# Order of feed-forward units and attention steps within each pipeline slot on one engine, with a matching adjustment to the step schedule

A Trainium2 kernel in raw Bass, reviewed for correctness before it was run.

## The reference

~~~python
import numpy as np
import jax
import jax.numpy as jnp
def _softmax(x, axis=-1):
    return jax.nn.softmax(x, axis=axis)
def _gelu(x):
    return jax.nn.gelu(x, approximate=True)
def _silu(x):
    return jax.nn.silu(x)
def _sigmoid(x):
    return jax.nn.sigmoid(x)
def _layernorm(x, axis=-1, eps=1e-05):
    m = jnp.mean(x, axis=axis, keepdims=True)
    v = jnp.var(x, axis=axis, keepdims=True)
    return (x - m) / jnp.sqrt(v + eps)
def _scatter_add(tgt, idx, src, axis=0):
    return tgt.at[idx].add(src)
def _segment_sum(src, seg, n):
    return jax.ops.segment_sum(src, seg, n)
kernel_name = 'mk_metaformer_d1_conv_nhwc512_r4_25d84a'
def setup_inputs(seed: int=0):
    np.random.seed(seed)
    _w = jnp.asarray
    def _rec_inputs():
        import jax
        import jax.numpy as jnp
        _gk = jax.random.key(seed)
        x = -0.0001538 + 1 * jax.random.normal(jax.random.fold_in(_gk, 1), (16, 16, 48, 128), jnp.float32)
        return x
    x = _rec_inputs()
    def _L0_conv_setup():
        import jax, jax.numpy as jnp
        import numpy as np
        import math
        H = 8
        MAX_POS = 48
        MAX_PART = 16
        def _rel_bias(table, L, max_len):
            b = table[max_len - L:max_len + L - 1]
            idx = jnp.arange(L)
            rel = idx[None, :] - idx[:, None] + (L - 1)
            return jnp.transpose(b[rel], (2, 0, 1))
        key = jax.random.key(seed)
        ks = jax.random.split(key, 7)
        B, N, T, C = (16, 16, 48, 128)
        s = 0.02
        return {'x': jax.random.normal(ks[0], (B, N, T, C), jnp.float32), 'Wq': jax.random.normal(ks[1], (C, C), jnp.float32) * s, 'Wk': jax.random.normal(ks[2], (C, C), jnp.float32) * s, 'Wv': jax.random.normal(ks[3], (C, C), jnp.float32) * s, 'Wo': jax.random.normal(ks[4], (C, C), jnp.float32) * s, 'rel_pos_bias': jax.random.normal(ks[5], (2 * MAX_POS - 1, H), jnp.float32) * s, 'particle_rel_pos_bias': jax.random.normal(ks[6], (2 * MAX_PART - 1, H), jnp.float32) * s}
    _L0_conv_all = _L0_conv_setup()
    _L0_conv_in = {k: v for k, v in _L0_conv_all.items() if k in ('Wq', 'Wk', 'Wv', 'Wo', 'rel_pos_bias', 'particle_rel_pos_bias')}
    del _L0_conv_all
    def _L0_ffn_setup():
        import jax, jax.numpy as jnp
        import numpy as np
        K = 2
        key = jax.random.key(seed)
        ks = jax.random.split(key, 6)
        B, T, d, E, dff = (2, 512, 128, 8, 512)
        x = jax.random.normal(ks[0], (B, T, d), dtype=jnp.float32)
        Wg = jax.random.normal(ks[1], (d, E), dtype=jnp.float32) * 0.02
        W1 = jax.random.normal(ks[2], (E, d, dff), dtype=jnp.float32) * 0.02
        b1 = jnp.zeros((E, dff), dtype=jnp.float32)
        W2 = jax.random.normal(ks[3], (E, dff, d), dtype=jnp.float32) * 0.02
        b2 = jnp.zeros((E, d), dtype=jnp.float32)
        return {'x': x, 'Wg': Wg, 'W1': W1, 'b1': b1, 'W2': W2, 'b2': b2}
    _L0_ffn_all = _L0_ffn_setup()
    _L0_ffn_in = {k: v for k, v in _L0_ffn_all.items() if k in ('Wg', 'W1', 'b1', 'W2', 'b2')}
    del _L0_ffn_all
    return {'x': x, 'L0_conv_Wq': _L0_conv_in['Wq'], 'L0_conv_Wk': _L0_conv_in['Wk'], 'L0_conv_Wv': _L0_conv_in['Wv'], 'L0_conv_Wo': _L0_conv_in['Wo'], 'L0_conv_rel_pos_bias': _L0_conv_in['rel_pos_bias'], 'L0_conv_particle_rel_pos_bias': _L0_conv_in['particle_rel_pos_bias'], 'L0_ffn_Wg': _L0_ffn_in['Wg'], 'L0_ffn_W1': _L0_ffn_in['W1'], 'L0_ffn_b1': _L0_ffn_in['b1'], 'L0_ffn_W2': _L0_ffn_in['W2'], 'L0_ffn_b2': _L0_ffn_in['b2']}
def reference(x, L0_conv_Wq, L0_conv_Wk, L0_conv_Wv, L0_conv_Wo, L0_conv_rel_pos_bias, L0_conv_particle_rel_pos_bias, L0_ffn_Wg, L0_ffn_W1, L0_ffn_b1, L0_ffn_W2, L0_ffn_b2):
    import jax
    import jax.numpy as jnp
    def _L0_conv_ref(x, Wq, Wk, Wv, Wo, rel_pos_bias, particle_rel_pos_bias):
        import jax, jax.numpy as jnp
        import numpy as np
        import math
        H = 8
        MAX_POS = 48
        MAX_PART = 16
        def _rel_bias(table, L, max_len):
            b = table[max_len - L:max_len + L - 1]
            idx = jnp.arange(L)
            rel = idx[None, :] - idx[:, None] + (L - 1)
            return jnp.transpose(b[rel], (2, 0, 1))
        B, N, T, C = x.shape
        hd = C // H
        L = N * T
        xf = x.reshape(B, L, C)
        q = (xf @ Wq).reshape(B, L, H, hd).transpose(0, 2, 1, 3)
        k = (xf @ Wk).reshape(B, L, H, hd).transpose(0, 2, 1, 3)
        v = (xf @ Wv).reshape(B, L, H, hd).transpose(0, 2, 1, 3)
        att = jnp.einsum('bhqd,bhkd->bhqk', q, k) * (1.0 / math.sqrt(hd))
        att = att.reshape(B, H, N, T, N, T)
        bias_t = _rel_bias(rel_pos_bias, T, MAX_POS).reshape(1, H, 1, T, 1, T)
        bias_p = _rel_bias(particle_rel_pos_bias, N, MAX_PART).reshape(1, H, N, 1, N, 1)
        att = att + bias_t + bias_p
        causal = jnp.tril(jnp.ones((T, T), dtype=bool))
        att = jnp.where(causal[None, None, None, :, None, :], att, -jnp.inf)
        att = jax.nn.softmax(att.reshape(B, H, L, L), axis=-1)
        y = att @ v
        y = y.transpose(0, 2, 1, 3).reshape(B, L, C) @ Wo
        return y.reshape(B, N, T, C)
    def _L0_ffn_ref(x, Wg, W1, b1, W2, b2):
        import jax, jax.numpy as jnp
        import numpy as np
        K = 2
        logits = jnp.einsum('btd,de->bte', x, Wg)
        probs = jax.nn.softmax(logits, axis=-1)
        top_p, _top_i = jax.lax.top_k(probs, K)
        top_p = top_p / jnp.sum(top_p, axis=-1, keepdims=True)
        b2_sum = jnp.sum(b2, axis=0)
        out = jnp.zeros_like(x)
        for i in range(K):
            w_in = x * top_p[..., i:i + 1]
            h = jax.nn.gelu(jnp.einsum('btd,edf->ebtf', w_in, W1) + b1[:, None, None, :], approximate=False)
            out = out + jnp.einsum('ebtf,efd->btd', h, W2) + b2_sum
        return out
    def _gn(v, G=32, eps=1e-05):
        B_, H_, W_, C_ = v.shape
        g = v.reshape(B_, H_, W_, G, C_ // G)
        m = jnp.mean(g, axis=(1, 2, 4), keepdims=True)
        s = jnp.var(g, axis=(1, 2, 4), keepdims=True)
        return ((g - m) / jnp.sqrt(s + eps)).reshape(v.shape)
    def _ln_c(v, eps=1e-06):
        m = jnp.mean(v, axis=-1, keepdims=True)
        s = jnp.var(v, axis=-1, keepdims=True)
        return (v - m) / jnp.sqrt(s + eps)
    def _ln_t(v, eps=1e-05):
        m = jnp.mean(v, axis=-1, keepdims=True)
        s = jnp.var(v, axis=-1, keepdims=True)
        return (v - m) / jnp.sqrt(s + eps)
    def _to_tokens(v):
        B_, H_, W_, C_ = v.shape
        return v.reshape(B_, H_ * W_, C_)
    def _from_tokens(t, like):
        return t.reshape(like.shape)
    x = x + _L0_conv_ref(_ln_c(x), L0_conv_Wq, L0_conv_Wk, L0_conv_Wv, L0_conv_Wo, L0_conv_rel_pos_bias, L0_conv_particle_rel_pos_bias)
    t = _to_tokens(x)
    t = t + _L0_ffn_ref(_ln_t(t), L0_ffn_Wg, L0_ffn_W1, L0_ffn_b1, L0_ffn_W2, L0_ffn_b2)
    x = _from_tokens(t, x)
    return x
_drawn_inputs = setup_inputs
def setup_inputs(seed=0):
    import zlib
    import numpy as np
    out = dict(_drawn_inputs(seed))
    spreads = {'L0_ffn_b1': (0.0, 0.1), 'L0_ffn_b2': (0.0, 0.1)}
    factors = {'L0_conv_Wq': 8.0,
     'L0_conv_Wk': 8.0,
     'L0_conv_Wv': 8.0,
     'L0_conv_Wo': 8.0,
     'L0_conv_rel_pos_bias': 8.0,
     'L0_conv_particle_rel_pos_bias': 8.0,
     'L0_ffn_Wg': 8.0}
    for name, (base, spread) in spreads.items():
        noise = np.random.default_rng([zlib.crc32(name.encode()), seed]).standard_normal(out[name].shape)
        drawn = base * np.exp(spread * noise) if base else spread * noise
        out[name] = jnp.asarray(drawn.astype(out[name].dtype))
    for name, factor in factors.items():
        out[name] = (out[name] * factor).astype(out[name].dtype)
    return out
~~~

## The kernel before

This version passed the check below.

Parts that the change does not touch are left out, as marked.

~~~python
from contextlib import ExitStack
import concourse.bass as bass
from concourse import mybir
F32 = mybir.dt.float32
F32R = mybir.dt.float32r
BF16 = mybir.dt.bfloat16
I32 = mybir.dt.int32
ALU = mybir.AluOpType
ACT = mybir.ActivationFunctionType
AX = mybir.AxisListType
P = 128
BATCHES, PARTS, TIMES, C = 16, 16, 48, 128
HEADS, HD = 8, 16
TOK = PARTS * TIMES
TPT = P // PARTS
TILES = TOK // P
GH = 4
GROUPS = HEADS // GH
EXPERTS, DFF = 8, 512
FT = DFF // P
UNITS_PER_CHUNK = EXPERTS * FT
CHUNKS = 2
CT = TOK // CHUNKS
HT = TILES // CHUNKS
UNITS = CHUNKS * UNITS_PER_CHUNK
LAG = 4
NHS = 4
QCOLS = 512
ZW = 2688
DIVC = 256
NEG = -1e30
LN_EPS = (1e-6, 1e-5)
RSQRT_SEED = 1597463007.0
NEWTON = 3
Z_AT = {(0, 0): 0, (1, 0): 512, (2, 0): 896, (4, 1): 1152, (3, 0): 1408, (5, 1): 1536,
        (3, 1): 1664, (2, 1): 1920, (1, 1): 2176, (0, 1): 2432}
def attention_plan():
    plan = [(-5, "stats", 0), (-4, "seed", 0), (-4, "root", (0, 0)), (-3, "root", (0, 1)), (-3, "root", (0, 2)),
            (-2, "scale", (0, 0)), (-1, "scale", (0, 1))]
    plan += [(1, "turn", 0), (3, "query", 0), (3, "key", 0), (4, "value", 0)]
    plan += [(4, "stack", (0, hh)) for hh in range(GH)]
    plan += [(9 + n, "maxima", (0, n // 3, n % 3)) for n in range(12)]
    plan += [(22, "rows", 0)]
    for hh in range(GH):
        plan += [(26, "scores", (0, hh, n)) for n in range(3)] + [(26, "stack", (1, hh))]
    plan += [(27, "mix", (0, 0)), (28, "mix", (0, 1))]
    late = [(30 + n, "divide", (0, n)) for n in range(3)] + [(31 + 3 * n // 4, "maxima", (1, n // 3, n % 3)) for n in range(12)]
    plan += sorted(late, key=lambda step: step[0])
    plan += [(41, "rows", 1)]
    plan += [(44, "scores", (1, n // 3, n % 3)) for n in range(12)]
    plan += [(45, "mix", (1, 0)), (46, "mix", (1, 1))]
    plan += [(47 + n, "divide", (1, n)) for n in range(3)]
    plan += [(51, "project", 0), (51, "load", 1), (51, "stats", 1), (52, "seed", 1), (52, "root", (1, 0)), (53, "root", (1, 1)),
             (53, "root", (1, 2)), (54, "scale", (1, 0)), (54, "scale", (1, 1))]
    plan += [(56, "turn", 1), (57, "gate", 0), (58, "weigh", 0), (60, "split", 0), (61, "split", 1)]
    return plan
PLAN = attention_plan()
WIDE_STEPS = ("turn", "query", "key", "value", "maxima", "rows", "scores", "divide", "project", "split")
NARROW_STEPS = ("mix", "gate")
WIDE = {(s, a): n for n, (s, a) in enumerate([(s, a) for _, s, a in PLAN if s in WIDE_STEPS])}
NARROW = {(s, a): n for n, (s, a) in enumerate([(s, a) for _, s, a in PLAN if s in NARROW_STEPS])}
assert len(WIDE) % 2 == 0
WPB = len(WIDE) // 2
NPB = len(NARROW)
VCHAIN = 2 * (5 + 3 * NEWTON) + 2 * TOK // DIVC + 7
NH1 = 4
class Round:
    def __init__(self, eng, b):
        self.eng, self.b, self.base = eng, b, {}
    def at(self, per, n):
        if isinstance(self.b, int):
            return per * self.b + n
        if per not in self.base:
            self.base[per] = self.eng.snap(self.b * per)
        return self.base[per] + n
def window(ap, offset, dims):
    return bass.AP(ap.tensor, ap.offset + offset, [list(ap.ap[0])] + [list(d) for d in dims])
def build(nc, x, Wq, Wk, Wv, Wo, time_bias, part_bias, Wg, W1, b1, W2, b2, out):
    with ExitStack() as ctx:
        def sb(name, shape, dt=F32):
            return ctx.enter_context(nc.sbuf_tensor(name, shape, dt))
        def ps(name, shape):
            return ctx.enter_context(nc.psum_tensor(name, shape, F32))
        def sem(name):
            return ctx.enter_context(nc.semaphore(name))
        w1_hi = sb("w1_hi", [P, EXPERTS, DFF], F32R)
        w1_lo = sb("w1_lo", [P, EXPERTS, DFF], F32R)
        w2 = sb("w2", [P, EXPERTS * FT, C])
        b1_col = sb("b1_col", [P, EXPERTS * FT])
        b2_row = sb("b2_row", [P, C])
        wqkv = sb("wqkv", [P, 3, C])
        wo_pad = sb("wo_pad", [P, GROUPS, C])
        wg = sb("wg", [P, EXPERTS])
        ident = sb("ident", [P, P])
        spread = sb("spread", [P, P])
        bias_rows = sb("bias_rows", [P, GH, TOK], F32R)
        key_hot = sb("key_hot", [P, GROUPS, P], F32R)
        query_table = sb("query_table", [P, HEADS, TOK], BF16)
        x_in = sb("x_in", [P, TILES, C])
        xs = sb("xs", [P, TILES, C])
        xn = sb("xn", [P, TILES, C])
        act_t = sb("act_t", [P, TOK])
        halves = sb("halves", [P, 4, TOK])
        mixed = sb("mixed", [P, TOK])
        mixed_n = [act_t, halves[:, 1, :]]
        val = sb("val", [P, TILES, HEADS, 2 * HD])
        qst = sb("qst", [P, GH, TOK], F32R)
        kst = sb("kst", [P, GH, TOK], F32R)
        z = sb("z", [P, GH, ZW])
        maxes = sb("maxes", [P, GH * TILES])
        max_rows = sb("max_rows", [GH * TILES, 2, P])
        stats = act_t[:, 0:TILES * 6].rearrange("p (i s) -> p i s", s=6)
        moments = sb("moments", [P, TILES, 2])
        ln_v = sb("ln_v", [P, TILES])
        ln_i = sb("ln_i", [P, TILES], I32)
        ln_y = sb("ln_y", [P, TILES])
        ln_t = sb("ln_t", [P, TILES])
        sorted_l, shifted, gate_e = (halves[:, 3, QCOLS + 48 * n:QCOLS + 48 * (n + 1)].rearrange(
            "p (i e) -> p i e", e=EXPERTS) for n in range(3))
        gate_s = sb("gate_s", [P, TILES, 4])
        probs = sb("probs", [P, TILES, 2])
        top = sb("top", [P, TILES, 2])
        ratio = sb("ratio", [P, TILES, 2])
        x0_hi = sb("x0_hi", [P, TOK], F32R)
        x0_lo = sb("x0_lo", [P, TOK], F32R)
        ratio_b = sb("ratio_b", [P, TOK])
        res = sb("res", [P, TILES, C])
        h0 = sb("h0", [P, 2, CT])
        h1 = sb("h1", [P, NH1, CT])
        hsum = sb("hsum", [P, NHS, CT])
        outt = sb("outt", [P, HT, C])
        wide = [ps("wide0", [P, 1024]), ps("wide1", [P, 1024])]
        zps = [ps("zps0", [P, 512]), ps("zps1", [P, 512])]
        acc = ps("acc", [P, 512])
        narrow = ps("narrow", [P, 512])
        w1_stage = z[:, 0, 0:2048], z[:, 1, 0:2048]
        one_hot = z[0:48, 2, 0:128]
        hot_stage = z[0:48, 2, 128:256]
        z_flat = z[:, :, :].rearrange("p g c -> p (g c)")
        raw = [halves[:, :, :], z_flat[:, 6912:6912 + GH * TOK].rearrange("p (h t) -> p h t", h=GH)]
        t_stage = z[0:8, 2, 256:256 + 48 * 8]
        p_stage = z[32:48, 2, 256:256 + 16 * 8]
        b2_stage = z[0:8, 2, 768:896]
        twos = z[0:8, 2, 896:1024]
        b1_stage = z[0:32, 2, 1024:1152]
        rel = z_flat[0:48, 9984:9984 + TOK]
        weights_loaded = sem("weights_loaded")
        w1_loaded = sem("w1_loaded")
        pool_set = sem("pool_set")
        vec_set = sem("vec_set")
        raw_ready = sem("raw_ready")
        raw_masked = sem("raw_masked")
        rel_ready = sem("rel_ready")
        bias_split = sem("bias_split")
        bias_placed = sem("bias_placed")
        table_filled = sem("table_filled")
        table_used = sem("table_used")
        setup_filled = sem("setup_filled")
        setup_done = sem("setup_done")
        act_set = sem("act_set")
        vec_met = sem("vec_met")
        sp_met = sem("sp_met")
        x_loaded = sem("x_loaded")
        vec_chain = sem("vec_chain")
        xn_ready = sem("xn_ready")
        high_ready = sem("high_ready")
        stack_loaded = [sem(f"stack_loaded{n}") for n in range(GH)]
        rows_high = sem("rows_high")
        rows_loaded = sem("rows_loaded")
        wide_filled = [sem("wide_filled0"), sem("wide_filled1")]
        wide_free = [sem("wide_free0"), sem("wide_free1")]
        narrow_filled = sem("narrow_filled")
        narrow_free = sem("narrow_free")
        gate_shifted = sem("gate_shifted")
        gate_exped = sem("gate_exped")
        split_high = sem("split_high")
        res_ready = sem("res_ready")
        z_filled = sem("z_filled")
        z1_ready = sem("z1_ready")
        h0_ready = sem("h0_ready")
        h1_ready = sem("h1_ready")
        hsum_ready = sem("hsum_ready")
        hsum_used = sem("hsum_used")
        out_ready = sem("out_ready")
        out_stored = sem("out_stored")
        block = ctx.enter_context(nc.Block())
        def rounds(eng, attention, unit, after):
            first = Round(eng, 0)
            for _, step, a in PLAN:
                attention(first, step, a)
            for slot, step, a in PLAN:
                if slot < 0:
                    attention(Round(eng, 1), step, a)
            for m in range(LAG):
                unit(first, m)
            def slots(this, following, ahead):
                for k in range(UNITS):
                    for slot, step, a in PLAN if following else ():
                        if slot == k:
                            attention(following, step, a)
                    for slot, step, a in PLAN if following else ():
                        if slot + UNITS == k:
                            attention(ahead, step, a)
                    if k + LAG < UNITS:
                        unit(this, k + LAG)
                    elif following:
                        unit(following, k + LAG - UNITS)
                    after(this, k)
            with eng.Fori(0, BATCHES - 1) as f:
                slots(Round(eng, f), Round(eng, f + 1), Round(eng, f + 2))
            slots(Round(eng, BATCHES - 1), None, None)
        def wide_at(r, step, a):
            n = WIDE[step, a]
            return n % 2, r.at(WPB, n // 2), r.at(WPB, n // 2 + 1)
        def taken(r, step, a):
            n = WIDE[step, a]
            return wide_free[n % 2], r.at(WPB, n // 2 + 1)
        @block.sync
        def _(sp):
            for a in range(2):
                for e in range(4):
                    sp.dma_start(z[:, a, e * DFF:(e + 1) * DFF], W1[4 * a + e]).then_inc(w1_loaded, 16)
            n = 0
            for dst, src in ((t_stage.rearrange("p (m h) -> p m h", h=HEADS),
                              bass.AP(time_bias.tensor, time_bias.offset, [[HEADS, TPT], [HEADS, TIMES], [1, HEADS]])),
                             (p_stage.rearrange("p (m h) -> p m h", h=HEADS),
                              bass.AP(part_bias.tensor, part_bias.offset, [[HEADS, PARTS], [HEADS, PARTS], [1, HEADS]])),
                             (b2_stage, b2), (b1_stage, b1.rearrange("e (t p) -> (e t) p", p=P)),
                             (wqkv[:, 0, :], Wq), (wqkv[:, 1, :], Wk), (wqkv[:, 2, :], Wv), (wg[:, :], Wg),
                             (w2[:, :, :], W2.rearrange("e (t p) d -> p (e t) d", p=P))):
                sp.dma_start(dst, src).then_inc(weights_loaded, 16)
                n += 1
            sp.wait_ge(pool_set, 1)
            for h in range(HEADS):
                c = h % GH
                sp.dma_start(wo_pad[32 * c:32 * c + HD, h // GH, :], Wo[h * HD:(h + 1) * HD, :]).then_inc(weights_loaded, 16)
                n += 1
            assert n == WEIGHT_DMAS
            def load_x(b):
                for tl in range(TPT):
                    sp.dma_start(x_in[tl * PARTS:(tl + 1) * PARTS, :, :],
                                 x[b].rearrange("n (i t) c -> t n i c", t=TPT)[tl]).then_inc(x_loaded, 16)
            load_x(0)
            for g in range(GROUPS):
                sp.wait_ge(pool_set, POOL_SET)
                sp.wait_ge(bias_split, 4 * (g + 1))
                for row, n, half, src in ((0, TPT, qst, 0), (TPT, TPT, kst, 0), (16, PARTS, qst, 32), (32, PARTS, kst, 32)):
                    to = slice(64 * g + row, 64 * g + row + n)
                    sp.dma_start(bias_rows[to, :, :].bitcast(F32), half[src:src + n, :, :].bitcast(F32)).then_inc(bias_placed, 16)
                    sp.dma_start(key_hot[to, g, :].bitcast(F32), hot_stage[src:src + n, :]).then_inc(bias_placed, 16)
            def attention(r, step, a):
                if step == "load":
                    following = (r.b + 1) % BATCHES if isinstance(r.b, int) else sp.snap((r.b + 1) & (BATCHES - 1))
                    sp.wait_ge(*taken(r, "project", 0))
                    sp.sem_inc(sp_met, 1)
                    load_x(following)
                elif step == "stack":
                    g, hh = a
                    h = g * GH + hh
                    if g == 0:
                        if hh == 0:
                            if isinstance(r.b, int):
                                sp.wait_ge(bias_placed, BIAS_DMAS * 16)
                            sp.wait_ge(*taken(r, "key", 0))
                    else:
                        n = WIDE["scores", (0, hh, 2)]
                        sp.wait_ge(wide_filled[n % 2], r.at(WPB, n // 2 + 1))
                    rows = slice(h * HD, (h + 1) * HD)
                    for n, (q, k) in enumerate(((0, 2), (1, 2), (0, 3), (1, 3))):
                        dst = slice(n * HD, (n + 1) * HD)
                        sp.dma_start(qst[dst, hh, :].bitcast(F32), halves[rows, q, :]).then_inc(stack_loaded[hh], 16)
                        sp.dma_start(kst[dst, hh, :].bitcast(F32), halves[rows, k, :]).then_inc(stack_loaded[hh], 16)
                elif step == "rows":
                    sp.wait_ge(*taken(r, "rows", a))
                    for s in range(2):
                        sp.dma_start(qst[64 + s:65 + s, :, :].bitcast(F32).rearrange("p g (i t) -> p (g i) t", t=P),
                                     max_rows[:, s, :]).then_inc(rows_loaded, 16)
            def after(r, k):
                if k % UNITS_PER_CHUNK == UNITS_PER_CHUNK - 1:
                    c = k // UNITS_PER_CHUNK
# ... lines 281 to 285 left out
            sp.sem_inc(out_stored, 16)
            rounds(sp, attention, lambda r, m: None, after)
            sp.wait_ge(x_loaded, 16 * TPT * (BATCHES + 1))
            sp.wait_ge(out_stored, 16 * (TPT * CHUNKS * BATCHES + 1))
        @block.gpsimd
        def _(pool):
# ... lines 292 to 324 left out
            pool.sem_inc(hsum_ready, NH1)
            def unit(r, m):
                pool.wait_ge(h1_ready, r.at(UNITS, m + 1))
                pool.wait_ge(hsum_used, r.at(UNITS, m + 1))
                pool.tensor_tensor(hsum[:, m % NHS, :], h0[:, m % 2, :], h1[:, m % NH1, :],
                                   ALU.add).then_inc(hsum_ready, 1)
            rounds(pool, lambda r, step, a: None, unit, lambda r, k: None)
        @block.scalar
        def _(act):
# ... lines 334 to 337 left out
            act.sem_inc(h0_ready, 2)
            def attention(r, step, a):
                if step in WIDE_STEPS:
                    s, _, filled = wide_at(r, step, a)
                    w = wide[s]
                if step == "turn":
                    act.wait_ge(wide_filled[s], filled)
                    act.copy(act_t[:, :], w[:, 0:TOK]).then_inc(wide_free[s], 1)
                elif step in ("query", "key"):
                    n, scale = (0, HD ** -0.5) if step == "query" else (2, 1.0)
                    act.wait_ge(wide_filled[s], filled)
                    act.activation(halves[:, n, :].bitcast(F32R), w[:, 0:TOK], ACT.Copy, scale=scale).then_inc(high_ready, 1)
# ... lines 350 to 357 left out
                elif step == "scores":
                    g, hh, part = a
                    act.wait_ge(wide_filled[s], filled)
                    if not (g == 0 and isinstance(r.b, int) and r.b == 0) and hh == 0 and part == 0:
                        n = NARROW["mix", (1 - g, 1)]
                        act.wait_ge(narrow_filled, r.at(NPB, n + 1 - (NPB if g == 0 else 0)))
                    z0, z1 = ((0, 896), (896, 1664), (1664, ZW))[part]
                    act.activation(z[:, hh, z0:z1], w[:, 0:z1 - z0], ACT.Exp).then_inc(wide_free[s], 1)
                elif step == "mix":
                    g, qc = a
                    n = NARROW[step, a]
                    cols = QCOLS if qc == 0 else TOK - QCOLS
                    act.wait_ge(narrow_filled, r.at(NPB, n + 1))
                    if g == 1:
                        act.wait_ge(*taken(r, "divide", (0, qc + 1)))
                    act.copy(mixed[:, qc * QCOLS:qc * QCOLS + cols], narrow[:, 0:cols]).then_inc(narrow_free, 1)
                elif step == "gate":
                    act.wait_ge(gate_shifted, r.at(1, 1))
                    act.activation(gate_e[:, :, :], shifted[:, :, :], ACT.Exp).then_inc(gate_exped, 1)
                elif step == "split":
                    act.wait_ge(wide_filled[s], filled)
                    if not (isinstance(r.b, int) and r.b == 0):
                        act.wait_ge(z_filled, r.at(UNITS, (a + 1) * UNITS_PER_CHUNK - UNITS))
                        act.wait_ge(z1_ready, r.at(UNITS, (a + 1) * UNITS_PER_CHUNK - UNITS + 2))
                    act.copy(x0_hi[:, a * CT:(a + 1) * CT], w[:, 0:CT]).then_inc(split_high, 1)
                    act.copy(ratio_b[:, a * CT:(a + 1) * CT], w[:, 512:512 + CT]).then_inc(split_high, 1)
            def unit(r, m):
                j = m % UNITS_PER_CHUNK
                act.wait_ge(hsum_ready, r.at(UNITS, m - 1 + NH1))
                act.wait_ge(z1_ready, r.at(UNITS, m + 1 + 2))
                act.activation(h0[:, m % 2, :], zps[m % 2][:, 0:CT], ACT.Gelu, bias=b1_col[:, j:j + 1]).then_inc(h0_ready, 1)
                act.activation(h1[:, m % NH1, :], h1[:, m % NH1, :], ACT.Gelu, bias=b1_col[:, j:j + 1]).then_inc(h1_ready, 1)
            act.wait_ge(act_set, 2)
            rounds(act, attention, unit, lambda r, k: None)
        @block.vector
        def _(vec):
# ... lines 394 to 431 left out
            chain = [0]
            def attention(r, step, a):
                def link(ins):
                    chain[0] += 1
# ... lines 436 to 440 left out
                if step in ("stats", "scale"):
                    src = x_in if a in (0, (0, 0), (0, 1)) else xs
                if step == "stats":
                    if a == 0:
                        chain[0] = 0
                        vec.wait_ge(x_loaded, r.at(16 * TPT, 16 * TPT))
                    else:
                        vec.wait_ge(*taken(r, "project", 0))
                    for i in range(TILES):
# ... lines 450 to 468 left out
                elif step == "scale":
                    a, half = a
                    vec.wait_ge(vec_chain, r.at(VCHAIN, chain[0]))
                    if a == 0 and not (isinstance(r.b, int) and r.b == 0):
                        n = WIDE["split", 1]
                        vec.wait_ge(wide_filled[n % 2], r.at(WPB, n // 2 + 1 - WPB))
                    for i in range(half * HT, (half + 1) * HT):
# ... lines 476 to 478 left out
                elif step in ("query", "key"):
                    n, scale = (0, HD ** -0.5) if step == "query" else (2, 1.0)
                    vec.wait_ge(high_ready, r.at(2, 1 + n // 2))
                    vec.scalar_tensor_tensor(out=halves[:, n + 1, :].bitcast(F32R), in0=w[:, 0:TOK], scalar=scale,
# ... lines 483 to 505 left out
                    vec.wait_ge(vec_chain, link(vec.reciprocal(mixed_n[g][:, cols], w[:, 0:DIVC])))
                    vec.tensor_tensor(mixed_n[g][:, cols], mixed[:, cols], mixed_n[g][:, cols],
                                      ALU.mult).then_inc(wide_free[s], 1)
                elif step == "project":
                    vec.wait_ge(wide_filled[s], filled)
                    vec.tensor_tensor(xs[:, :, :], w[:, 0:TOK].rearrange("p (i c) -> p i c", c=C),
                                      x_in[:, :, :], ALU.add).then_inc(wide_free[s], 1)
                elif step == "gate":
                    n = NARROW[step, a]
                    vec.wait_ge(narrow_filled, r.at(NPB, n + 1))
                    vec.sem_inc(vec_met, 1)
                    for i in range(TILES):
                        ins = vec.max(sorted_l[:, i, :], narrow[:, i * EXPERTS:(i + 1) * EXPERTS])
                    ins.then_inc(narrow_free, 1)
                    vec.wait_ge(narrow_free, r.at(NPB, n + 1))
                    vec.tensor_tensor(shifted[:, :, :], sorted_l[:, :, :], window(sorted_l[:, 0, :], 0, [[EXPERTS, TILES], [0, EXPERTS]]),
                                      ALU.subtract).then_inc(gate_shifted, 1)
                elif step == "weigh":
                    vec.wait_ge(gate_exped, r.at(1, 1))
                    vec.wait_ge(vec_chain, link(vec.tensor_reduce(gate_s[:, :, 0], gate_e[:, :, :], AX.X, ALU.add)))
                    vec.wait_ge(vec_chain, link(vec.reciprocal(gate_s[:, :, 1], gate_s[:, :, 0])))
                    vec.wait_ge(vec_chain, link(vec.tensor_tensor(probs[:, :, :], gate_e[:, :, 0:2],
                                                                  window(gate_s[:, 0, :], 1, [[4, TILES], [0, 2]]), ALU.mult)))
                    vec.wait_ge(vec_chain, link(vec.tensor_reduce(gate_s[:, :, 2], probs[:, :, :], AX.X, ALU.add)))
                    vec.wait_ge(vec_chain, link(vec.reciprocal(gate_s[:, :, 3], gate_s[:, :, 2])))
                    vec.wait_ge(vec_chain, link(vec.tensor_tensor(top[:, :, :], probs[:, :, :],
                                                                  window(gate_s[:, 0, :], 3, [[4, TILES], [0, 2]]), ALU.mult)))
                    vec.wait_ge(vec_chain, link(vec.reciprocal(ratio[:, :, 0], top[:, :, 0])))
                    vec.tensor_tensor(ratio[:, :, 1], top[:, :, 1], ratio[:, :, 0], ALU.mult)
                    for i in range(TILES):
                        ins = vec.tensor_scalar(xn[:, i, :], xn[:, i, :], top[:, i, 0:1], None, ALU.mult)
                    ins.then_inc(xn_ready, 1)
                    assert chain[0] == VCHAIN
                elif step == "split":
                    vec.wait_ge(split_high, r.at(4, 2 * a + 2))
                    ins = vec.tensor_tensor(x0_lo[:, a * CT:(a + 1) * CT], w[:, 0:CT], x0_hi[:, a * CT:(a + 1) * CT],
                                            ALU.subtract)
                    ins.then_inc(wide_free[s], 1)
                    if not (isinstance(r.b, int) and r.b == 0) and a == 0:
                        vec.wait_ge(out_ready, r.at(CHUNKS, 1 - CHUNKS + 1))
                    if a == 0:
                        residual(r, 0)
                    elif isinstance(r.b, int) and r.b == 0:
                        residual(r, 1)
            def residual(r, c):
                ts = slice(c * HT, (c + 1) * HT)
                vec.tensor_tensor(res[:, ts, :], xs[:, ts, :], window(b2_row[:, :], 0, [[0, HT], [1, C]]),
                                  ALU.add).then_inc(res_ready, 1)
            def unit(r, m):
                c = m // UNITS_PER_CHUNK
                vec.wait_ge(z_filled, r.at(UNITS, m + 1))
                vec.wait_ge(hsum_ready, r.at(UNITS, m + 1))
                vec.tensor_tensor(h1[:, m % NH1, :], zps[m % 2][:, 0:CT], ratio_b[:, c * CT:(c + 1) * CT],
                                  ALU.mult).then_inc(z1_ready, 1)
            def after(r, k):
                if k % UNITS_PER_CHUNK == UNITS_PER_CHUNK - 1:
                    c = k // UNITS_PER_CHUNK
                    vec.wait_ge(hsum_used, r.at(UNITS, k + 1 + NHS))
                    vec.wait_ge(out_stored, r.at(16 * TPT * CHUNKS, 16 * (TPT * c + 1)))
                    vec.wait_ge(res_ready, r.at(CHUNKS, CHUNKS))
                    vec.tensor_tensor(outt[:, :, :], acc[:, 0:CT].rearrange("p (i c) -> p i c", c=C),
                                      res[:, c * HT:(c + 1) * HT, :], ALU.add).then_inc(out_ready, 1)
                    if c == 1 and not isinstance(r.b, int):
                        vec.wait_ge(out_ready, r.at(CHUNKS, CHUNKS + 1))
                        residual(r, 1)
            rounds(vec, attention, unit, after)
        @block.tensor
        def _(pe):
            pe.wait_ge(pool_set, POOL_SET)
            pe.wait_ge(weights_loaded, 16 * WEIGHT_DMAS)
            pe.transpose(narrow[:, 0:EXPERTS * FT], b1_stage, ident[0:32, 0:32]).then_inc(setup_filled, 1)
            pe.matmul(acc[:, 0:C], twos, b2_stage, start=True, stop=True).then_inc(setup_filled, 1)
            for h in range(HEADS):
                pe.wait_ge(rel_ready, h + 1)
                if h >= 1:
                    pe.wait_ge(table_used, h)
                pe.matmul(wide[0][:, 0:512], one_hot, rel[:, 0:512], start=True, stop=True)
                pe.matmul(wide[0][:, 512:TOK], one_hot, rel[:, 512:TOK], start=True, stop=True).then_inc(table_filled, 1)
            pe.wait_ge(act_set, 2)
            pe.wait_ge(table_used, HEADS)
            pe.wait_ge(bias_placed, 16 * BIAS_DMAS)
            pe.wait_ge(vec_set, 4)
            pe.wait_ge(setup_done, 1)
            pe.sem_inc(hsum_used, NHS)
            def attention(r, step, a):
                if step in WIDE_STEPS:
                    s, free, _ = wide_at(r, step, a)
                    w = wide[s]
                    if not (isinstance(free, int) and free <= 0):
                        pe.wait_ge(wide_free[s], free)
                if step in NARROW_STEPS:
                    free = r.at(NPB, NARROW[step, a])
                    if not (isinstance(free, int) and free <= 0):
                        pe.wait_ge(narrow_free, free)
                if step == "turn":
                    pe.wait_ge(xn_ready, r.at(5, 2 * (a + 1)))
                    for i in range(TILES):
                        ins = pe.transpose(w[:, i * P:(i + 1) * P], xn[:, i, :], ident[:, :])
                    ins.then_inc(wide_filled[s], 1)
                elif step in ("query", "key"):
                    pe.wait_ge(*taken(r, "turn", 0))
                    n = 0 if step == "query" else 1
                    pe.matmul(w[:, 0:512], wqkv[:, n, :], act_t[:, 0:512], start=True, stop=True)
                    pe.matmul(w[:, 512:TOK], wqkv[:, n, :], act_t[:, 512:TOK], start=True,
                              stop=True).then_inc(wide_filled[s], 1)
                elif step == "value":
                    for i in range(TILES):
                        ins = pe.matmul(w[:, i * P:(i + 1) * P], act_t[:, i * P:(i + 1) * P], wqkv[:, 2, :],
                                        start=True, stop=True)
                    ins.then_inc(wide_filled[s], 1)
                elif step == "maxima":
                    g, hh, part = a
                    if part == 0:
                        pe.wait_ge(stack_loaded[hh], r.at(2 * 8 * 16, (g + 1) * 8 * 16))
                    for i, k0, k1, at in (((5, 0, 512, 0), (5, 512, 768, 512), (1, 0, 256, 768)),
                                          ((4, 0, 512, 0), (4, 512, 640, 512), (2, 0, 384, 640)),
                                          ((3, 0, 512, 0), (0, 0, 128, 512)))[part]:
                        ins = pe.matmul(w[:, at:at + k1 - k0], qst[0:64, hh, i * P:(i + 1) * P],
                                        kst[0:64, hh, k0:k1], start=True, stop=True)
                    ins.then_inc(wide_filled[s], 1)
                elif step == "rows":
                    pe.wait_ge(*taken(r, "maxima", (a, GH - 1, 2)))
                    pe.transpose(w[0:GH * TILES, 0:P], maxes[:, :], ident[:, :]).then_inc(wide_filled[s], 1)
                elif step == "scores":
                    g, hh, part = a
                    if hh == 0 and part == 0:
                        pe.wait_ge(rows_loaded, r.at(2 * 16 * GROUPS, 2 * 16 * (g + 1)))
                    for i, q0, q1, at in (((0, 0, 512, 0), (1, 128, 512, 512)),
                                          ((2, 256, 512, 0), (4, 512, 768, 256), (3, 384, 512, 512), (5, 640, 768, 640)),
                                          ((3, 512, 768, 0), (2, 512, 768, 256), (1, 512, 768, 512), (0, 512, 768, 768)))[part]:
                        pe.matmul(w[:, at:at + q1 - q0], kst[:, hh, i * P:(i + 1) * P], qst[:, hh, q0:q1],
                                  start=True, stop=False)
                        ins = pe.matmul(w[:, at:at + q1 - q0], key_hot[:, g, :], bias_rows[:, hh, q0 - i * P:q1 - i * P],
                                        start=False, stop=True)
                    ins.then_inc(wide_filled[s], 1)
                elif step == "mix":
                    g, qc = a
                    tiles = ((0, 0), (1, 128), (2, 256), (3, 384)) if qc == 0 else \
                        ((0, 0), (1, 0), (2, 0), (3, 0), (4, 0), (5, 128))
                    width = QCOLS if qc == 0 else TOK - QCOLS
                    for n, (i, q0) in enumerate(tiles):
                        for hh in range(GH):
# ... lines 648 to 653 left out
                elif step == "divide":
                    g, n = a
                    pe.wait_ge(narrow_free, r.at(NPB, NARROW["mix", (g, n * DIVC // QCOLS)] + 1))
                    pe.matmul(w[:, 0:DIVC], spread[:, :], mixed[:, n * DIVC:(n + 1) * DIVC], start=True,
                              stop=True).then_inc(wide_filled[s], 1)
                elif step == "project":
                    pe.wait_ge(*taken(r, "divide", (1, TOK // DIVC - 1)))
# ... lines 661 to 664 left out
                    ins.then_inc(wide_filled[s], 1)
                elif step == "gate":
                    pe.wait_ge(*taken(r, "turn", 1))
                    for i in range(TILES):
                        ins = pe.matmul(narrow[:, i * EXPERTS:(i + 1) * EXPERTS], act_t[:, i * P:(i + 1) * P], wg[:, :],
                                        start=True, stop=True)
                    ins.then_inc(narrow_filled, 1)
                elif step == "split":
                    pe.wait_ge(xn_ready, r.at(5, 5))
                    for n in range(HT):
# ... lines 675 to 678 left out
                    ins.then_inc(wide_filled[s], 1)
            def unit(r, m):
                c, j = divmod(m, UNITS_PER_CHUNK)
                e, t = divmod(j, FT)
                if j == 0:
                    pe.wait_ge(*taken(r, "split", c))
                pe.wait_ge(h0_ready, r.at(UNITS, m + 1))
                cols = slice(c * CT, (c + 1) * CT)
                zp = zps[m % 2][:, 0:CT]
                hi, lo = w1_hi[:, e, t * P:(t + 1) * P], w1_lo[:, e, t * P:(t + 1) * P]
                pe.matmul(zp, lo, x0_hi[:, cols], start=True, stop=False)
                pe.matmul(zp, hi, x0_lo[:, cols], start=False, stop=False)
                pe.matmul(zp, hi, x0_hi[:, cols], start=False, stop=True).then_inc(z_filled, 1)
            def after(r, k):
                c, j = divmod(k, UNITS_PER_CHUNK)
                pe.wait_ge(hsum_ready, r.at(UNITS, k + 1 + NH1))
                if j == 0:
                    pe.wait_ge(out_ready, r.at(CHUNKS, c + 1))
                for n in range(HT):
                    ins = pe.matmul(acc[:, n * P:(n + 1) * P], hsum[:, k % NHS, n * P:(n + 1) * P], w2[:, j, :],
                                    start=(j == 0 and n == 0), stop=(j == UNITS_PER_CHUNK - 1), skip_group_check=True)
                ins.then_inc(hsum_used, 1)
            rounds(pe, attention, unit, after)
WEIGHT_DMAS = 9 + HEADS
POOL_SET = 19
BIAS_DMAS = 8 * GROUPS
_INS = ["x", "L0_conv_Wq", "L0_conv_Wk", "L0_conv_Wv", "L0_conv_Wo", "L0_conv_rel_pos_bias",
        "L0_conv_particle_rel_pos_bias", "L0_ffn_Wg", "L0_ffn_W1", "L0_ffn_b1", "L0_ffn_W2", "L0_ffn_b2"]
def kernel(**inputs):
    import numpy as np
    import concourse.bacc as bacc
    from concourse.bass_utils import run_bass_kernel_spmd
    nc = bacc.Bacc("TRN2", target_bir_lowering=False, num_devices=1)
    arrays, args = {}, []
    for name in _INS:
        a = np.ascontiguousarray(inputs[name])
        arrays[f"in_{name}"] = a
        args.append(nc.dram_tensor(f"in_{name}", a.shape, mybir.dt.from_np(a.dtype), kind="ExternalInput").ap())
    args.append(nc.dram_tensor("out_dram", (BATCHES, PARTS, TIMES, C), F32, kind="ExternalOutput").ap())
# ... lines 718 to 721 left out
~~~

## The change

The kernel interleaves the feed-forward units of one batch with the attention steps of the next, slot by slot, on five engines that share one plan. The change lets the Vector engine issue its feed-forward unit and the chunk epilogue of a slot before that slot's attention steps, so the `z` to `h1` multiply that feeds ScalarE is not held up behind maxima, divides or normalisation work. Step 0 of `split` moves from slot 60 to 59, so that the new order still produces `x0_lo` before unit 0 of the next batch, which is issued in slot 60. The other engines keep steps before units.

~~~diff
--- before.py
+++ after.py
@@ -51,9 +51,9 @@
     plan += [(45, "mix", (1, 0)), (46, "mix", (1, 1))]
     plan += [(47 + n, "divide", (1, n)) for n in range(3)]
     plan += [(51, "project", 0), (51, "load", 1), (51, "stats", 1), (52, "seed", 1), (52, "root", (1, 0)), (53, "root", (1, 1)),
              (53, "root", (1, 2)), (54, "scale", (1, 0)), (54, "scale", (1, 1))]
-    plan += [(56, "turn", 1), (57, "gate", 0), (58, "weigh", 0), (60, "split", 0), (61, "split", 1)]
+    plan += [(56, "turn", 1), (57, "gate", 0), (58, "weigh", 0), (59, "split", 0), (61, "split", 1)]
     return plan
 PLAN = attention_plan()
 WIDE_STEPS = ("turn", "query", "key", "value", "maxima", "rows", "scores", "divide", "project", "split")
 NARROW_STEPS = ("mix", "gate")
@@ -183,9 +183,9 @@
         hsum_used = sem("hsum_used")
         out_ready = sem("out_ready")
         out_stored = sem("out_stored")
         block = ctx.enter_context(nc.Block())
-        def rounds(eng, attention, unit, after):
+        def rounds(eng, attention, unit, after, units_first=False):
             first = Round(eng, 0)
             for _, step, a in PLAN:
                 attention(first, step, a)
             for slot, step, a in PLAN:
@@ -193,20 +193,23 @@
                     attention(Round(eng, 1), step, a)
             for m in range(LAG):
                 unit(first, m)
             def slots(this, following, ahead):
+                def steps(k):
+                    for r, start in ((following, 0), (ahead, UNITS)):
+                        for slot, step, a in PLAN if r else ():
+                            if slot + start == k:
+                                attention(r, step, a)
                 for k in range(UNITS):
-                    for slot, step, a in PLAN if following else ():
-                        if slot == k:
-                            attention(following, step, a)
-                    for slot, step, a in PLAN if following else ():
-                        if slot + UNITS == k:
-                            attention(ahead, step, a)
+                    if not units_first:
+                        steps(k)
                     if k + LAG < UNITS:
                         unit(this, k + LAG)
                     elif following:
                         unit(following, k + LAG - UNITS)
                     after(this, k)
+                    if units_first:
+                        steps(k)
             with eng.Fori(0, BATCHES - 1) as f:
                 slots(Round(eng, f), Round(eng, f + 1), Round(eng, f + 2))
             slots(Round(eng, BATCHES - 1), None, None)
         def wide_at(r, step, a):
@@ -567,9 +570,9 @@
                                       res[:, c * HT:(c + 1) * HT, :], ALU.add).then_inc(out_ready, 1)
                     if c == 1 and not isinstance(r.b, int):
                         vec.wait_ge(out_ready, r.at(CHUNKS, CHUNKS + 1))
                         residual(r, 1)
-            rounds(vec, attention, unit, after)
+            rounds(vec, attention, unit, after, units_first=True)
         @block.tensor
         def _(pe):
             pe.wait_ge(pool_set, POOL_SET)
             pe.wait_ge(weights_loaded, 16 * WEIGHT_DMAS)
~~~

## The check

The check is the build for the chip, then a run in the instruction-level simulator with its race detector on. The run must end, and the outputs must be finite and agree with the reference within bounds. The ways it can end:

A. it passes
B. a data race: two accesses to the same memory (SBUF, PSUM or DRAM) that nothing orders, a PSUM bank conflict among them
C. a semaphore race: a wait that different increments can meet, or an increment or clear that is not ordered with a wait and can change what the wait sees
D. deadlock or hang: instructions wait on each other for ever, whether the build finds the cycle, the simulator stops, or the run times out
E. NaN or inf turns up in an output or on the way
F. wrong values: finite, but they differ from the reference by more than the check allows
G. a read of memory that was never written or still holds another tile's data, or an access out of bounds
H. the build refuses the kernel: no space, an operand or instruction that the hardware rules do not allow, or a check of the builder such as low-precision accumulation
I. the chip stops the program with an error

## The review, before the run

**What changes.** Only VectorE's program order changes, plus the slot of `split 0`. In slot k VectorE now runs `unit(k + 4)`, then `after(k)`, then `steps(k)`. TensorE still runs `steps(k)`, then `unit(k + 4)`. A TensorE step in slot k must therefore never need a VectorE step of the same slot k. VectorE would reach that step only after `vec.wait_ge(z_filled, r.at(UNITS, m + 1))` for m = k+4, and TensorE makes that increment only after its own steps.

**Same-slot dependences through the wide PSUM buffers (least trusted).** Step number n uses `wide[n % 2]`, and TensorE waits until step n-2 has freed it: `return n % 2, r.at(WPB, n // 2), ...`. Counting WIDE in plan order:
- turn 0, query 1, key 2, value 3, maxima of group 0 at 4–15, rows 16, scores 17–28.
- `late`, sorted stably by slot: divide(0,0) = 29 in slot 30. In slot 31, divide(0,1) = 30, maxima(1,0,0) = 31 and maxima(1,0,1) = 32, since `31 + 3 * n // 4` gives 31 for n = 0 and n = 1.

Slots up to 30 are sound:
- Value (n=3, slot 4) needs query, freed by VectorE in slot 3.
- The maxima of group 0 take one slot each.
- Scores 17 and 18 (slot 26) need VectorE steps of slots 20 and 22. Scores 19–28 need ScalarE frees only.

Slot 31 is not sound. TensorE issues n=30 and n=31; n=31 needs divide(0,0), freed in slot 30. Then n=32 waits on `wide_free[0]` for 32b + 16, which includes the free of n=30. That free is VectorE's `ALU.mult).then_inc(wide_free[s], 1)` in divide(0,1), also a slot 31 step.

In the first loop trip (f=0, following batch 1):
- TensorE waits for `wide_free[0]` ≥ 48. Batch 0 gave 32 and n = 0, 2, …, 28 of batch 1 gave 15, so it stands at 47.
- TensorE has issued units 0–34, so `z_filled` is 35. Unit 35 lies behind the stuck wait.
- VectorE enters slot 31 with unit 35 and waits for `z_filled` ≥ 36. Divide(0,1) lies behind it.
- `after(this, 31)` also sits in front of the steps. It waits on `hsum_used` from TensorE's `after(31)`, so it would close the same cycle alone.

ScalarE, GpSimd and SP supply neither missing increment. No visible code adds a spare count: `wide_free` starts at zero by TensorE's `free <= 0` test, and `z_filled` is compared with exactly m+1. The old order passed because VectorE issued divide(0,1) before unit 35.

**Prologue.** It runs the whole plan without units in the same order on every engine, so batch 0's attention gets through. The cycle needs the interleaved loop.

**Split move.** Unit 0 of the next batch is at slot 60. With units first, `split 0` in slot 60 would come after that unit and block it; slot 59 is right. `split 1` in slot 61 serves unit 32 and is early enough. ScalarE's `z_filled` and `z1_ready` waits for the rewrite of `x0_hi` and `ratio_b` ask for units already issued by slot 59.

**Refactored `steps`.** Following comes before ahead, as before; a `Round` is truthy and `None` skips. WIDE numbering is unchanged, because 58, 59, 61 keeps the plan order.

**Chain counter.** `weigh` (58) still precedes `stats` of the ahead round (59), which resets `chain[0]`. `split` shows no link.

**res and outt.** `residual(r, 0)` waits for `out_ready` 2f+2, met by chunk 0's epilogue. `residual(r, 1)` at slot 63 reads `xs` from `project` in slot 51. Both are safe.

**Races, numerics, memory.** Before slot 31, the reordered VectorE units touch `h1`, `zps` and `ratio_b`, which the attention steps of those slots do not use. Arithmetic, shapes, dtypes and allocation are unchanged.

Chances: A 4%, B 2%, C 1%, D 91%, E 0.5%, F 0.5%, G 0.5%, H 0.3%, I 0.2%.

Forecast: D.

## The result

The version deadlocked.

~~~text
DeadlockException: Deadlock detected!
simulate(): machine quiescent with 13 timeline(s) still parked — deadlock:
  core 0 I-1410: parked on SemWait { wait: SyncWait { sync_type: semaphore, id: 137, ant_name: Some("z1_ready"), wait_mode: sem_ge_reg, wait_value: None, wait_reg: Some("Activation_tmp_1406") }, receive_overhead_ns: 8 }
  core 0 I-1411: parked on DeviceAcquire { device: Engine { engine: Activation, component: WAIT_STAGE }, role: OTHER, parts: DeviceParts { mask: 65535, mode: 0 } }
  core 0 I-1413: parked on DeviceAcquire { device: Engine { engine: Activation, component: WAIT_STAGE }, role: OTHER, parts: DeviceParts { mask: 65535, mode: 0 } }
  core 0 I-2578: parked on SemWait { wait: SyncWait { sync_type: semaphore, id: 136, ant_name: Some("z_filled"), wait_mode: sem_ge_reg, wait_value: None, wait_reg: Some("DVE_tmp_2575") }, receive_overhead_ns: 11 }
  core 0 I-4418: parked on DeviceAcquire { device: Engine { engine: PE, component: WAIT_STAGE }, role: OTHER, parts: DeviceParts { mask: 65535, mode: 0 } }
  core 0 I-4418: parked on SemWait { wait: SyncWait { sync_type: semaphore, id: 128, ant_name: Some("wide_free0"), wait_mode: sem_ge_reg, wait_value: None, wait_reg: Some("PE_tmp_4415") }, receive_overhead_ns: 29 }
  core 0 I-4419: parked on DeviceAcquire { device: Engine { engine: PE, component: WAIT_STAGE }, role: OTHER, parts: DeviceParts { mask: 65535, mode: 0 } }
  core 0 I-4420: parked on DeviceAcquire { device: Engine { engine: PE, component: WAIT_STAGE }, role: OTHER, parts: DeviceParts { mask: 65535, mode: 0 } }
  core 0 I-4422: parked on DeviceAcquire { device: Engine { engine: PE, component: WAIT_STAGE }, role: OTHER, parts: DeviceParts { mask: 65535, mode: 0 } }
  core 0 I-5561: parked on SemWait { wait: SyncWait { sync_type: semaphore, id: 142, ant_name: Some("out_ready"), wait_mode: sem_ge_reg, wait_value: None, wait_reg: Some("SP_tmp_288") }, receive_overhead_ns: 0 }
  core 0 I-691: parked on SemWait { wait: SyncWait { sync_type: semaphore, id: 139, ant_name: Some("h1_ready"), wait_mode: sem_ge_reg, wait_value: None, wait_reg: Some("Pool_tmp_688") }, receive_overhead_ns: 8 }
  Core 0: ACT waits for DVE, DVE waits for PE, PE waits for ACT.
  The program has branches, so an instruction said to be still to come may never run.
  Core 0: ACT is stuck at I-1410 (Activation, kernel.py:391): z1_ready (Sem137) is 37 and must be >= 38. DVE I-2338 (TensorTensor, kernel.py:561) adds 1 on each pass of its loop, and DVE is stuck in that loop at I-2578; 123 more instructions would add to it.
[cut]
~~~

## The repair

A later version passed the same check. Against the failing version:

~~~diff
--- before.py
+++ after.py
@@ -38,19 +38,19 @@
     plan = [(-5, "stats", 0), (-4, "seed", 0), (-4, "root", (0, 0)), (-3, "root", (0, 1)), (-3, "root", (0, 2)),
             (-2, "scale", (0, 0)), (-1, "scale", (0, 1))]
     plan += [(1, "turn", 0), (3, "query", 0), (3, "key", 0), (4, "value", 0)]
     plan += [(4, "stack", (0, hh)) for hh in range(GH)]
     plan += [(9 + n, "maxima", (0, n // 3, n % 3)) for n in range(12)]
     plan += [(22, "rows", 0)]
     for hh in range(GH):
         plan += [(26, "scores", (0, hh, n)) for n in range(3)] + [(26, "stack", (1, hh))]
     plan += [(27, "mix", (0, 0)), (28, "mix", (0, 1))]
-    late = [(30 + n, "divide", (0, n)) for n in range(3)] + [(31 + 3 * n // 4, "maxima", (1, n // 3, n % 3)) for n in range(12)]
+    late = [(29 + n, "divide", (0, n)) for n in range(3)] + [(32 + 2 * n // 3, "maxima", (1, n // 3, n % 3)) for n in range(12)]
     plan += sorted(late, key=lambda step: step[0])
     plan += [(41, "rows", 1)]
     plan += [(44, "scores", (1, n // 3, n % 3)) for n in range(12)]
     plan += [(45, "mix", (1, 0)), (46, "mix", (1, 1))]
     plan += [(47 + n, "divide", (1, n)) for n in range(3)]
     plan += [(51, "project", 0), (51, "load", 1), (51, "stats", 1), (52, "seed", 1), (52, "root", (1, 0)), (53, "root", (1, 1)),
              (53, "root", (1, 2)), (54, "scale", (1, 0)), (54, "scale", (1, 1))]
     plan += [(56, "turn", 1), (57, "gate", 0), (58, "weigh", 0), (59, "split", 0), (61, "split", 1)]
     return plan
~~~

## Why

**The new rule of the schedule.** With `units_first=True`, VectorE runs `unit(k + 4)`, then `after(k)`, then the steps of slot k. TensorE still runs the steps first, then `unit(k + 4)` and `after(k)`. A TensorE step of slot k must therefore never need a VectorE step of the same slot. The plan breaks this rule in slot 31.

**The slot that breaks it.** The `late` line puts `divide (0, 1)` in slot 31. `31 + 3 * n // 4` is 31 for n = 0 and n = 1, so two maxima join it. In WIDE order these are steps 30, 31 and 32. Step n uses `wide[n % 2]` and needs step n-2 freed. Steps 30 and 31 need steps 28 and 29, which were freed by ScalarE in slot 26 and by VectorE in slot 30. Step 32 needs step 30, a VectorE step of slot 31.

**Placing the hang.** ScalarE waits in its unit for `r.at(UNITS, m + 1 + 2)`, which the tool gives as 38. With UNITS = 64 only the first trip, m = 35, fits, so this is slot 31. `z1_ready` at 37 means that VectorE has finished units 0–34.

The engines then stand as follows:
- **TensorE** has filled steps 30 and 31. Next in its order come the `wide_free[0]` wait of step 32, then `unit(35)`. Batch 0 gave 32 increments, and the even steps 0–28 of batch 1 gave 15. That makes 47, and 48 are needed.
- **VectorE** has next the `z_filled` wait of unit 35, then `after(31)`, then `divide (0, 1)`, which holds the 48th increment.

TensorE waits for VectorE's `divide`, and VectorE waits for TensorE's unit 35. These are the parked waits I-4418 (`wide_free0`) and I-2578 (`z_filled`). ScalarE's `z1_ready` wait is downstream of VectorE. The Pool wait on `h1_ready` and the SP wait on `out_ready` fit units and stores held up behind the same ring. The epilogue in `after(31)` would also have blocked VectorE: its `hsum_used` wait needs TensorE's `after(31)`, which follows the stuck step.

The tool's summary says "PE waits for ACT". ScalarE does increment `wide_free0` elsewhere, but the increment due here is shown in VectorE's `divide`. ScalarE has already passed its slot 31 steps. The printed message does not explain that arrow, and its tail is cut.

**The repair.** Both halves of the new `late` line matter. `29 + n` puts the divides in slots 29, 30 and 31. `32 + 2 * n // 3` puts the maxima in slots 32, 32, 33, 34, 34, 35 and so on. Steps 29–31 are now the three divides, one per slot. Steps 32 and 33 share slot 32 and need frees from slots 30 and 31. Later slots of maxima hold at most two steps, each needing frees from earlier slots; the twelve scores of slot 44 need frees from earlier slots or from ScalarE. The divides still follow the mixes of slots 27 and 28.

This cures the ring; no wait is loosened. By the same count, either half alone leaves three steps in one slot: divide 2 with two maxima in slot 31, or in slot 32. Both would lock again (not run).

`units_first` and the move of `split 0` to slot 59 stay in the passing version. The reorder passes the check with a plan that respects the new rule. The rewrite of the loop into `steps` plays no part in the hang.

The line that presets `z1_ready` is not shown; its value of 2 is read from ScalarE's wait.

## On a chip

The same ring should hang a chip: TensorE and VectorE would each sit on a semaphore wait whose increment lies behind the other's wait, and the run would end in an execution timeout. This rests on the code's wait order and on the Trainium skill's page "Debugging Trainium Hangs", which lists unsatisfiable semaphore waits as a cause of hangs; no chip run is shown.

## The review in hindsight

The review was right in letter, place and trip. The deciding step was to state the new rule first, that a TensorE step in slot k must "never need a VectorE step of the same slot k", and then to number the WIDE steps with their slots. That turned `31 + 3 * n // 4` into three steps in slot 31 and gave the figures 47 against 48 and 35 against 36. The tool's `z1_ready` of 37 against 38 confirms unit 35.

It also saw that `after(this, 31)` would block VectorE on its own. A repair that only got VectorE past unit 35 would therefore not have been enough.

One real gap did no harm: the rule was applied to TensorE only. ScalarE's `gate` in slot 57 waits on `gate_shifted` from VectorE's `gate` in the same slot, and ScalarE also runs its steps before its unit. The code closes this. VectorE's unit 61 needs TensorE's unit 61, whose `h0_ready` wait asks only for ScalarE units up to 59. It also needs Pool units up to 57. The passing repair keeps that pairing.

## What to carry to other kernels

When one engine's order inside a pipeline slot is changed and the others keep theirs, list every dependence that stays within one slot and check that it still runs forward in both engines' orders. With two alternating buffers, three uses placed in one slot make the third wait for the first, so a schedule built from integer division should be expanded into actual slot numbers and counted. Check the waits in the slot's epilogue too, since they move ahead of the steps together with the units.
